# A change to a kernel

A Trainium2 kernel in raw Bass. Each change is traced through the code before it is run; then its result is given, and at the end why.

## The inputs

From the reference program:

~~~python
kernel_name = 'mk_gps_d2_gnn_r16_37ac4c'
~~~

The reference program's inputs, by name, type and shape:

~~~text
x: float32 [3125, 256]
src: int32 [103125]
dst: int32 [103125]
edge_type_8: int32 [103125]
L0_gnn_theta_w: float32 [256, 256]
L0_gnn_theta_b: float32 [256]
L0_gnn_phi_w: float32 [256, 256]
L0_gnn_phi_b: float32 [256]
L0_mix_W_qkv: float32 [256, 768]
L0_mix_b_qkv: float32 [768]
L0_mix_W_out: float32 [256, 256]
L0_mix_b_out: float32 [256]
L0_ffn_Wr: float32 [256, 8]
L0_ffn_br: float32 [8]
L0_ffn_W1: float32 [8, 256, 512]
L0_ffn_b1: float32 [8, 512]
L0_ffn_W2: float32 [8, 512, 256]
L0_ffn_b2: float32 [8, 256]
L0_ffn_gamma: float32 [256]
L0_ffn_beta: float32 [256]
L1_gnn_basis: float32 [4, 256, 256]
L1_gnn_comp: float32 [8, 4]
L1_gnn_loop_w: float32 [256, 256]
L1_gnn_h_bias: float32 [256]
L1_gnn_ln_gamma: float32 [256]
L1_gnn_ln_beta: float32 [256]
L1_mix_W_qkv: float32 [256, 384]
L1_mix_W_out: float32 [128, 256]
L1_mix_b_out: float32 [256]
L1_ffn_gamma: float32 [256]
L1_ffn_beta: float32 [256]
L1_ffn_Wr: float32 [256, 8]
L1_ffn_br: float32 [8]
L1_ffn_W1: float32 [8, 256, 512]
L1_ffn_b1: float32 [8, 512]
L1_ffn_W2: float32 [8, 512, 256]
L1_ffn_b2: float32 [8, 256]
~~~

## The kernel

This version passes the check below. Parts that the changes do not touch are left out, as marked.

~~~python
import concourse.bass as bass
from concourse import mybir
from contextlib import ExitStack
F32 = mybir.dt.float32
I32 = mybir.dt.int32
U32 = mybir.dt.uint32
ALU = mybir.AluOpType
ACT = mybir.ActivationFunctionType
AX = mybir.AxisListType.X
N, D = 3125, 256
NODE_P, NT = 125, 25
GRP = 5
NG = NT // GRP
DK = D // 128
EDGES = 103125
LANES = 128
RING = 16
# ... lines 18 to 20 left out
ROUNDS = STEPS // RING
EMPTY = LANES * STEPS
# ... lines 23 to 29 stand in the diff
LN_EPS = 1e-5
assert NODE_P * NT == N and LANES * STEPS > EDGES and TAIL == RING // 2 and SLOT_BLOCKS % TURN == 0
class Own:
    def __init__(self, eng, sem):
        self.eng, self.sem, self.done = eng, sem, 0
    def step(self, ins):
        ins.then_inc(self.sem, 1)
        self.done = self.done + 1
    def settle(self):
        self.eng.wait_ge(self.sem, self.done)
    def link(self, ins):
        self.step(ins)
        self.settle()
    def loop(self, i, start, per):
        self.base, self.per = self.done, per
        self.done = (i - start) * per + self.base
    def left(self, turns):
        self.done = self.base + turns * self.per
def free(g, u, slots):
    before = slots if u >= slots else GRP - max(w for w in range(GRP) if w % slots == u) + u
# ... lines 50 to 52 left out
def hold(eng, K, sem, value):
    eng.wait_ge(sem, value).then_inc(K.waits_passed, 1)
def variances(nc, K, own, tiles, n, act_asks):
    S, P = K.S[:NODE_P, tiles, :], NODE_P
# ... lines 57 to 64 left out
    P = NODE_P
# ... lines 66 to 71 left out
def setup(nc, K, sem):
# ... lines 73 to 76 left out
    xs_ready, xs_free, xt_psum, xt_free, xt_copied = (sem(n) for n in ("xs_ready", "xs_free", "xt_psum", "xt_free", "xt_copied"))
# ... lines 78 to 80 left out
    P = NODE_P
    PS, A = K.PS, K.arena
# ... lines 83 to 87 left out
    rows = K.G[:, 0:15, :].rearrange("p s d -> p (s d)")[:P, 0:GRP * 768]
    cg = K.arena[:P, 2 * NT * D + STEPS + 256:2 * NT * D + STEPS + 256 + GRP * STEPS].rearrange("p (s k) -> p s k", s=GRP)
    with nc.Block() as block:
        @block.sync
        def _(sp):
            sp.dma_start(dsti, K.in_dst).then_inc(loaded_e, 16)
            for g in range(NG):
                tiles = slice(g * GRP, (g + 1) * GRP)
                sp.dma_start(K.X[:P, tiles, :], K.in_x.rearrange("(p t) d -> p t d", t=NT)[:, tiles, :]).then_inc(loaded_x[g], 16)
# ... lines 97 to 221 left out
        self.base = K.landed_total
# ... lines 223 to 236 left out
def gather_sync(nc, K, sp, L):
    def one(i, steps, first):
        for b in range(steps // HB):
            sp.wait_ge(L.folded, i * RING + HB * (b + 1))
            sp.dma_start(K.hist3[:, bass.ds(i * RING + b * HB, HB), :], K.G[:, b * HB:(b + 1) * HB, :]
                         ).then_inc(L.written[b], 16)
            if steps == RING and b % 2 == 1:
                stage_index(nc, K, sp, L, i + 1, b // 2)
    gather_rounds(sp, one)
def gather_pool(nc, K, pool, L):
    def one(i, steps, first):
        for s in range(steps):
            if s % (RING // 2) == 0:
                hold(pool, K, L.index_staged[s // (RING // 2)], i * 16 + 16)
            if s % HB == 0 and not first:
                hold(pool, K, L.written[s // HB], i * 16)
                hold(pool, K, L.folded, (i - 1) * RING + s + HB + 1)
            if first and s == RING - 1:
                pool.wait_ge(L.folded, 1)
            nc.gpsimd.indirect_dma_start(K.G[:, s, :], None, L.table,
                                         bass.IndirectOffsetOnAxis(ap=K.index_sb[:, s:s + 1], axis=0)
                                         ).then_inc(K.landed[s], 16)
    gather_rounds(pool, one)
def gather_fold(nc, K, v, L, i, steps, first, beside=None):
# ... lines 261 to 274 left out
        last = nc.tensor.transpose(K.PS[:, 0, k * 128:(k + 1) * 128], K.G[:, TAIL - 1, k * 128:(k + 1) * 128], K.ident[:])
# ... lines 276 to 278 left out
        last = nc.tensor.transpose(K.PS[:, 1, k * 128:(k + 1) * 128], K.trail[:, k, 0:LANES], K.ident[:])
# ... lines 280 to 315 left out
def gather0_mix0(nc, K, sem):
# ... lines 317 to 325 left out
    P, PS, A = NODE_P, K.PS, K.arena
    K2 = A[:P, 0:NT * D].rearrange("p (t d) -> p t d", d=D)
    K.dst_part = K2
# ... lines 329 to 335 left out
    wqk = piece(DK * 512).rearrange("p (k n) -> p k n", k=DK)
    wv, wvT, wout = (piece(DK * D).rearrange("p (k n) -> p k n", k=DK) for _ in range(3))
    K.KVW = KVW = piece(DK * D).rearrange("p (k n) -> p k n", k=DK)
    K.wE = wE = piece(DK * 512).rearrange("p (k n) -> p k n", k=DK)
    kvT = piece(DK * D).rearrange("p (k n) -> p k n", k=DK)
    K.trail = piece(DK * (1 + LANES)).rearrange("p (k n) -> p k n", k=DK)
    K.rowE = piece(512)[0:1, :]
# ... lines 343 to 351 left out
    with nc.Block() as block:
# ... lines 353 to 368 left out
        def _(act):
# ... lines 370 to 372 left out
            with act.Fori(0, NG) as g:
                for u in range(GRP):
                    nc.scalar.copy(K.xTs[:, u], K.XT[:, :, bass.ds((g * GRP + u) * P, P)]).then_inc(x_staged, 1)
# ... lines 376 to 393 left out
            with act.Fori(0, NG) as g:
                for u in range(GRP):
                    nc.scalar.copy(K.xTs[:, u], K.XT[:, :, bass.ds((g * GRP + u) * P, P)]).then_inc(x_staged, 1)
# ... lines 397 to 405 left out
            nc.scalar.activation(K.nrm[:, 2:4], K.nrm[:, 0:2], ACT.Sqrt).then_inc(norm_root, 1)
            act.wait_ge(acc_free, NT + GRP)
            act.sem_inc(ae_free, GRP)
            with act.Fori(0, NG) as g:
                for u in range(GRP):
# ... lines 411 to 414 left out
                    nc.scalar.copy(K.xTs[:, u], K.XT[:, :, cols]).then_inc(x_staged, 1)
                    nc.scalar.copy(K.ys[:, u, 0:DK * P].rearrange("p (k n) -> p k n", k=DK), K.Q2T[:, :, cols]).then_inc(q_staged, 1)
                for u in range(GRP):
                    t = g * GRP + u
                    hold(act, K, mix_added, t + 1)
                    nc.scalar.copy(tile_of(K.dst_part, t), PS[:P, u, 0:D]).then_inc(ae_free, 1)
        @block.tensor
        def _(pe):
            pe.wait_ge(centred, 1)
            with pe.Fori(0, NG) as g:
                for u in range(GRP):
                    t = g * GRP + u
                    pe.wait_ge(x_staged, t + 1)
# ... lines 428 to 430 left out
                    nc.tensor.matmul(PS[:P, u, :], K.ones[0:1, 0:P], rowqkv[:, 0:512], start=False, stop=True).then_inc(qk_psum, 1)
                for u in range(GRP):
# ... lines 433 to 435 left out
                    for k in range(DK):
                        last = nc.tensor.transpose(PS[:, 5 + u % 3, k * P:(k + 1) * P], K.xs[:P, u, k * 128:(k + 1) * 128], K.ident[:P, :P])
                    last.then_inc(q2T_psum, 1)
# ... lines 439 to 445 stand in the diff
                    pe.wait_ge(x_staged, t + 1 + NT)
                    pe.wait_ge(v_free, free(g, u, 3))
                    for k in range(DK):
                        nc.tensor.matmul(PS[:P, u % 3, 0:D], K.xTs[:, u, k, :], wv[:, k, :], start=k == 0, stop=False)
                    nc.tensor.matmul(PS[:P, u % 3, 0:D], K.ones[0:1, 0:P], rowqkv[:, 512:768], start=False, stop=True).then_inc(v_psum, 1)
                for u in range(GRP):
                    t = g * GRP + u
                    pe.wait_ge(vk_ready, t + 1)
                    for k in range(DK):
                        nc.tensor.matmul(PS[:, 5, k * D:(k + 1) * D], K.xs[:P, u, k * 128:(k + 1) * 128],
                                         K2[:, bass.ds(t, 1), :].rearrange("p a d -> p (a d)"), start=False, stop=False)
                        last = nc.tensor.matmul(PS[:, 6, k:k + 1], K.ys[:P, u, k * 128:(k + 1) * 128], K.ones[:P, 0:1],
# ... lines 458 to 464 stand in the diff
                    nc.tensor.matmul(PS[:, 3, k * D:(k + 1) * D], wvT[:, d, k * 128:(k + 1) * 128], wout[:, d, :], start=d == 0, stop=d == DK - 1)
# ... lines 466 to 474 left out
            with pe.Fori(0, NG) as g:
                for u in range(GRP):
                    t = g * GRP + u
                    pe.wait_ge(x_staged, t + 1 + 2 * NT)
# ... lines 479 to 481 left out
                    nc.tensor.matmul(PS[:P, u, :], K.ones[0:1, 0:P], K.rowE, start=False, stop=True).then_inc(ae_psum, 1)
# ... lines 483 to 491 left out
        @block.vector
        def _(v):
            own = K.own_v
            own.eng = v
            own.link(nc.vector.memset(K.zeros[:], 0.0))
            own.link(nc.vector.memset(K.G[:, RING - 1, :], 0.0))
            lane_factors(nc, K, own)
            gather_fold(nc, K, v, L, 0, RING, True)
            v.wait_ge(cnt_back, 16)
# ... lines 501 to 523 left out
            nc.vector.tensor_copy(K.nrm[:, 0:2], PS[:, 6, 0:2]).then_inc(kv_copied, 1)
# ... lines 525 to 536 left out
            with v.Fori(0, NG) as g:
                def constant_part(s):
                    u, X = s // 3, K.X[:P]
                    if s % 3 == 0 and u < GRP:
                        t = g * GRP + u
                        v.wait_ge(ae_psum, t + 1)
                        nc.vector.tensor_tensor(tile_of(X, t), tile_of(X, t), PS[:P, u, D:2 * D], ALU.add).then_inc(mix_added, 1)
                def attention_part(s):
                    u, X = s // 3, K.X[:P]
# ... lines 546 to 570 left out
def tile_of(buf, t):
    return buf[:, bass.ds(t, 1), :].rearrange("p a d -> p (a d)")
def col(buf, t):
    return buf[:NODE_P, bass.ds(t, 1)]
def ends0(nc, K, sem):
    m_used, summed = sem("e0_m_used"), sem("e0_summed")
    P, G, X = NODE_P, K.G, K.X[:NODE_P]
    base = list(K.landed_total)
# ... lines 579 to 623 left out
def add_normed_vector(nc, K, v, own, a, gamma, normed):
    P, X = NODE_P, K.X[:NODE_P]
# ... lines 626 to 638 left out
def experts0(nc, K, sem):
# ... lines 640 to 642 left out
     h_psum, h_ready, y_psum, y_free, asks_a, gives_a, asks_x, gives_x, loaded_next, comp_psum) = (sem("f0_" + n) for n in names)
    P, PS, A, XT = NODE_P, K.PS, K.arena, K.XT
# ... lines 645 to 653 left out
    b2 = [piece(D)[:P] for _ in range(2)]
# ... lines 655 to 669 left out
    K.relW = A[:, ARENA - DK * E8 * D:ARENA].rearrange("p (k n) -> p k n", k=DK)
# ... lines 671 to 674 left out
    K.srcf = srcf = Gf[:, 4 * DK * D:4 * DK * D + IC]
# ... lines 676 to 682 left out
    base = list(K.landed_total)
    CAP = -(-N * 5 // (4 * E8))
    with nc.Block() as block:
# ... lines 686 to 780 left out
        def _(v):
# ... lines 782 to 846 left out
            def experts_sum(g):
# ... lines 848 to 851 left out
                hold(v, K, own.sem, own.done)
# ... lines 853 to 856 left out
                for u in range(GRP):
                    t = g * GRP + u
                    hold(v, K, own.sem, own.done)
                    hold(v, K, y_psum, t + 1)
                    nc.vector.tensor_tensor(tile_of(a, t), tile_of(a, t), PS[:P, 5 + u % 3, 0:D], ALU.add).then_inc(y_free, 1)
# ... lines 862 to 867 left out
            def normed_sum(g):
# ... lines 869 to 873 left out
                hold(v, K, own.sem, own.done)
                own.step(nc.vector.tensor_tensor(a[:, tiles, :], a[:, tiles, :], group_rows(gb[:P, 0:D]), ALU.mult))
                hold(v, K, own.sem, own.done)
                own.step(nc.vector.tensor_tensor(K.X[:P, tiles, :], K.X[:P, tiles, :], a[:, tiles, :], ALU.add))
                hold(v, K, own.sem, own.done)
# ... lines 879 to 893 left out
            normed_sum(NG - 1)
# ... lines 895 to 902 stand in the diff
    P, PS, A, XT = NODE_P, K.PS, K.arena, K.XT
    RW = E8 * D
# ... lines 905 to 910 stand in the diff
            group(g, False, False)
        group(NG - 1, False, True)
# ... lines 913 to 920 stand in the diff
                    t = g * GRP + u
                    sp.wait_ge(act_full, t + 1)
                    sp.wait_ge(dve_free, 1 + t)
                    sp.dma_start(K.htab.rearrange("(p t r) d -> p t (r d)", t=NT, r=E8)[:, bass.ds(t, 1), :].rearrange("p a n -> p (a n)"),
                                 H[:, u, :]).then_inc(stored[u], 16)
            for u in range(GRP):
                sp.wait_ge(stored[u], 16 * NG)
            sp.wait_ge(index_stored, 16)
        @block.scalar
        def _(act):
            def staged(t, u):
                hold(act, K, xt_psum, t + 1)
                pt = PS[:, u % 2, 0:DK * P].rearrange("p (k n) -> p k n", k=DK)
                nc.scalar.copy(K.xTs[:, u], pt).then_inc(x_staged, 1)
                nc.scalar.copy(XT[:, :, bass.ds(t * P, P)], pt).then_inc(xt_free, 1)
            def group(g, first, last):
                for u in range(GRP):
                    t = g * GRP + u
                    if not first:
                        act.wait_ge(stored[u], g * 16)
                    for c in range(2):
                        act.wait_ge(chunk_psum[c], t + 1)
                        copied = nc.scalar.copy(H[:, u, c * 512:(c + 1) * 512], PS[:P, 2 + c, :])
                        copied.then_inc(act_free if c == 0 else act_full, 1)
# ... lines 945 to 951 left out
        def _(pe):
            def transposed(t, u, start):
                pe.wait_ge(xs_ready, t + 1)
                if not start:
                    pe.wait_ge(xt_free, t if u == 0 else t - 1)
                for k in range(DK):
                    last_k = nc.tensor.transpose(PS[:, u % 2, k * P:(k + 1) * P], K.xs[:P, u, k * 128:(k + 1) * 128], K.ident[:P, :P])
                last_k.then_inc(xt_psum, 1)
            def group(g, first, last):
                for u in range(GRP):
                    t = g * GRP + u
                    pe.wait_ge(x_staged, t + 1)
                    for c in range(4):
                        if not (first and u == 0):
                            pe.wait_ge((act_free, act_full, staged_free, dve_free)[c], t)
                        for k in range(DK):
                            last_k = nc.tensor.matmul(PS[:P, 2 + c, :], K.xTs[:, u, k, :], W[:, k, c * 512:(c + 1) * 512], start=k == 0, stop=k == DK - 1)
                        last_k.then_inc(chunk_psum[c], 1)
# ... lines 970 to 975 left out
        def _(v):
            def normalised(t, u):
                nc.vector.tensor_scalar(K.xs[:P, u], tile_of(K.X[:P], t), col(K.rstd, t), col(K.nmr, t), ALU.mult, ALU.add).then_inc(xs_ready, 1)
            def group(g, first, last):
                for u in range(GRP):
# ... lines 981 to 984 left out
                    if not first:
                        v.wait_ge(stored[u], g * 16)
                    for c in (2, 3):
                        v.wait_ge(chunk_psum[c], t + 1)
# ... lines 989 to 994 stand in the diff
    names = """loaded x_staged kq_psum kq_free v_psum v_free kq_done max_ready exp_ready kT_psum kT_free acc_free ctx_done
               ctx_ready ctxT_psum ctxT_ready w_psum end_weights q_staged ae_psum ae_free mix_added""".split()
    (loaded, x_staged, kq_psum, kq_free, v_psum, v_free, kq_done, max_ready, exp_ready, kT_psum, kT_free, acc_free, ctx_done,
# ... lines 998 to 1000 left out
    P, PS, A, XT = NODE_P, K.PS, K.arena, K.XT
# ... lines 1002 to 1013 left out
    K.trail = piece(DK * (1 + LANES)).rearrange("p (k n) -> p k n", k=DK)
    kmax, ksum, kfac = piece(1), piece(NT), piece(1)
    K.own_part = piece(NT * D)[:P].rearrange("p (t d) -> p t d", d=D)
# ... lines 1017 to 1021 left out
    with nc.Block() as block:
# ... lines 1023 to 1034 left out
        def _(act):
# ... lines 1036 to 1038 left out
            with act.Fori(0, NG) as g:
                for u in range(GRP):
                    nc.scalar.copy(K.xTs[:, u], XT[:, :, bass.ds((g * GRP + u) * P, P)]).then_inc(x_staged, 1)
                for u in range(GRP):
                    t = g * GRP + u
                    hold(act, K, kq_psum, t + 1)
                    nc.scalar.copy(KQ[:, :, bass.ds(t * P, P)], PS[:, u, 0:2 * P].rearrange("p (a n) -> p a n", a=2)).then_inc(kq_free, 1)
                    hold(act, K, v_psum, t + 1)
                    nc.scalar.copy(tile_of(V, t), PS[:P, 5 + u % 3, 0:128]).then_inc(v_free, 1)
            act.wait_ge(max_ready, 1)
            with act.Fori(0, NG) as g:
# ... lines 1050 to 1054 left out
                for u in range(GRP):
# ... lines 1056 to 1058 left out
                    nc.scalar.copy(K.xs[:P, u, 0:128], PS[:P, u % 3, 0:128]).then_inc(kT_free, 1)
            act.sem_inc(ae_free, GRP)
            with act.Fori(0, NG) as g:
                for u in range(GRP):
                    t = g * GRP + u
                    hold(act, K, ae_free, t + 1)
                    nc.scalar.copy(K.xTs[:, u], XT[:, :, bass.ds(t * P, P)]).then_inc(x_staged, 1)
                    nc.scalar.copy(K.ys[:, u, 128:128 + P], KQ[:, 0, bass.ds(t * P, P)]).then_inc(q_staged, 1)
                for u in range(GRP):
                    t = g * GRP + u
                    hold(act, K, mix_added, t + 1)
                    nc.scalar.copy(tile_of(K.own_part, t), PS[:P, u, 0:D]).then_inc(ae_free, 1)
        @block.tensor
        def _(pe):
            pe.wait_ge(loaded, 16 * len(loads))
            with pe.Fori(0, NG) as g:
                for u in range(GRP):
                    t = g * GRP + u
                    pe.wait_ge(x_staged, t + 1)
# ... lines 1078 to 1084 left out
                    for k in range(DK):
                        last = nc.tensor.matmul(PS[:P, 5 + u % 3, 0:128], K.xTs[:, u, k, :], wqkv[:, k, 256:384], start=k == 0, stop=k == DK - 1)
# ... lines 1087 to 1093 stand in the diff
                    pe.wait_ge(exp_ready, t + 1)
                    pe.wait_ge(kT_free, free(g, u, 3))
                    nc.tensor.transpose(PS[:P, u % 3, 0:128], K.ys[:, u, 0:P], K.ident[:]).then_inc(kT_psum, 1)
                for u in range(GRP):
# ... lines 1098 to 1104 stand in the diff
            nc.tensor.matmul(PS[:, 6, 0:D], ctxT, wout, start=True, stop=True).then_inc(w_psum, 1)
            pe.wait_ge(end_weights, 1)
            with pe.Fori(0, NG) as g:
                for u in range(GRP):
# ... lines 1109 to 1111 left out
                    pe.wait_ge(x_staged, t + 1 + NT)
# ... lines 1113 to 1115 left out
                    nc.tensor.matmul(PS[:P, u, D:2 * D], K.ys[:, u, 128:128 + P], Wmix, start=False, stop=True).then_inc(ae_psum, 1)
# ... lines 1117 to 1119 left out
        def _(v):
# ... lines 1121 to 1135 left out
            v.wait_ge(ctx_done, 1)
# ... lines 1137 to 1150 left out
            with v.Fori(0, NG) as g:
                def mix_part(s):
                    u, X = s // 3, K.X[:P]
                    if s % 3 == 0 and u < GRP:
                        t = g * GRP + u
                        v.wait_ge(ae_psum, t + 1)
                        nc.vector.tensor_tensor(tile_of(X, t), tile_of(X, t), PS[:P, u, D:2 * D], ALU.add).then_inc(mix_added, 1)
# ... lines 1158 to 1164 left out
def ends1(nc, K, sem):
    names = "loaded m_used gelu_done asks gives stats_ready normed".split()
    loaded, m_used, gelu_done, asks, gives, stats_ready, normed = (sem("e1_" + n) for n in names)
    P, G, a = NODE_P, K.G, K.own_part
    base = list(K.landed_total)
    gamma = K.wphi[:, 0, :]
    with nc.Block() as block:
        @block.sync
        def _(sp):
            sp.dma_start(gamma, K.ins["gamma_beta1"][:, 0:D].broadcast_to([128, D])).then_inc(loaded, 16)
# ... lines 1175 to 1178 left out
        def _(act):
            with act.Fori(0, NG) as g:
                for u in range(GRP):
                    t = g * GRP + u
                    hold(act, K, m_used, t + 1)
                    nc.scalar.activation(tile_of(a, t), K.xs[:P, u], ACT.Gelu).then_inc(gelu_done, 1)
# ... lines 1185 to 1188 left out
        def _(v):
# ... lines 1190 to 1193 left out
            with v.Fori(0, NG) as g:
                own.loop(g, 0, GRP)
                for u in range(GRP):
# ... lines 1197 to 1199 left out
                    nc.vector.tensor_tensor(K.xs[:P, u], G[:P, u, :], tile_of(a, t), ALU.add).then_inc(m_used, 1)
# ... lines 1201 to 1208 left out
            add_normed_vector(nc, K, v, own, a, gamma, normed)
    ends_taken(K)
# ... lines 1211 to 1222 stand in the diff
        def piece(n):
            at[0] += n
            assert at[0] <= buf.shape[1]
# ... lines 1226 to 1232 left out
    b2 = piece(E8 * D).rearrange("p (e d) -> p e d", e=E8)
# ... lines 1234 to 1242 left out
    before, rowi = piece(128), piece(128).bitcast(I32)
# ... lines 1244 to 1246 left out
    count, base_row, partf = piece(E8)[:P], piece(E8)[:P], piece(1)
    slotf = piece(NT)[:P]
# ... lines 1249 to 1263 stand in the diff
    big = [(W1[:, :, 0:DK * F], ins["ffn1_W1"].rearrange("(e p) n -> p e n", p=128)),
           (W1[:, :, DK * F:W1_WORDS], ins["ffn1_b1"].rearrange("(e p) n -> p e n", p=128)),
# ... lines 1266 to 1270 left out
    def groups(eng, one):
        with eng.Fori(0, NG // 2) as h:
            one(h * 2, K.xs)
            one(h * 2 + 1, K.ys)
# ... lines 1275 to 1284 stand in the diff
        @block.sync
        def _(sp):
            for dst, src in loads:
                sp.dma_start(dst, src).then_inc(loaded, 16)
# ... lines 1289 to 1298 stand in the diff
            sp.wait_ge(out_stored, 16 * NG)
        @block.gpsimd
        def _(pool):
# ... lines 1302 to 1346 stand in the diff
                    if first and u == 0:
                        transposed(0, 0)
                    if not (last and u == TURN - 1):
                        transposed(j + 1, u + 1)
                    act.wait_ge(h_psum, j + 1)
                    if not (first and u < 2):
                        act.wait_ge(y_psum, j - 1)
                    for f in range(FK):
                        last_f = nc.scalar.activation(hs[u % 2][:, f * 128:(f + 1) * 128], PS[:, 2 + u % 2, f * 128:(f + 1) * 128], ACT.Gelu,
                                                      bias=w1[u % 2][:, DK * F + f:DK * F + f + 1])
                    last_f.then_inc(h_ready, 1)
            turns(act, one)
        @block.tensor
        def _(pe):
            pe.wait_ge(loaded, 16 * len(loads))
# ... lines 1362 to 1373 stand in the diff
                    pe.wait_ge(xt_free, t + 1 + GRP)
                    pe.wait_ge(lg_free, free(g, u, 3))
                    for k in range(DK):
                        last_k = nc.tensor.matmul(PS[:P, 4 + u % 3, 0:E8], K.xTs[:, u, k, :], wr[:, k, :], start=k == 0, stop=k == DK - 1)
                    last_k.then_inc(lg_psum, 1)
# ... lines 1379 to 1384 left out
            def transposed(i, u):
                s = u % TURN
                pe.wait_ge(rows_in[s], 16 * (i + 1 + u // TURN))
# ... lines 1388 to 1394 stand in the diff
                pe.wait_ge(h_ready, j + 1)
                if not (isinstance(j, int) and j < 2):
                    pe.wait_ge(y_out, j - 1)
# ... lines 1398 to 1400 left out
                last_f.then_inc(y_psum, 1)
            def one(i, first, last):
                if first:
                    transposed(0, 0)
                for u in range(TURN):
                    j = i * TURN + u
                    if not (last and u == TURN - 1):
                        transposed(i, u + 1)
                    pe.wait_ge(rowT_ready, j + 1)
                    pe.wait_ge(w1_ready, j + 1)
                    if not (first and u < 2):
                        pe.wait_ge(h_ready, j - 1)
# ... lines 1413 to 1419 stand in the diff
            turns(pe, one)
            output(SLOT_BLOCKS - 1, SLOT_BLOCKS - 1)
        @block.vector
        def _(v):
            own = K.own_v
            own.eng = v
            link = own.link
            norm_stats(nc, K, v, own, asks, gives)
# ... lines 1428 to 1433 stand in the diff
            link(nc.vector.tensor_scalar(before, rowf, partf, None, ALU.is_gt))
            v.wait_ge(loaded, 16 * len(loads))
            v.sem_inc(lg_free, GRP)
            def logits(g):
# ... lines 1438 to 1444 stand in the diff
                for u in range(GRP):
                    t = g * GRP + u
                    own.step(nc.vector.tensor_scalar(buf[:P, u], tile_of(K.X[:P], t), col(K.rstd, t), col(K.nmr, t), ALU.mult, ALU.add))
# ... lines 1448 to 1464 stand in the diff
            def largest(m, pick):
# ... lines 1466 to 1505 left out
            for k, pick in enumerate((pick1, pick2)):
                link(nc.vector.tensor_tensor(pick, pick, pos, ALU.mult))
                link(nc.vector.tensor_reduce(slotf, pick, AX, ALU.add))
                nc.vector.tensor_copy(slot_i[:, k, :], slotf).then_inc(slots_ready, 1)
                v.wait_ge(slots_ready, k + 1)
            link(nc.vector.tensor_tensor(block_cmp, blocks_upto[0:1].unsqueeze(1).broadcast_to([1, SLOT_BLOCKS, E8]),
                                         rowf[0:1, 0:SLOT_BLOCKS].unsqueeze(2).broadcast_to([1, SLOT_BLOCKS, E8]), ALU.is_le))
# ... lines 1513 to 1518 stand in the diff
                return v.value_load(expert_i[0:1, bass.ds(j, 1)], min_val=0, max_val=E8 - 1)
# ... lines 1520 to 1531 stand in the diff
                    weights(0, 0)
                for u in range(TURN):
                    j = i * TURN + u
                    if not (last and u == TURN - 1):
# ... lines 1536 to 1554 stand in the diff
    with ctx:
        def sb(name, shape, dt=F32):
            return ctx.enter_context(nc.sbuf_tensor(name, shape, dt))
        def sem(name):
            return nc.alloc_semaphore(name)
        def dram(name, shape, dt=F32):
            return nc.dram_tensor(name, shape, dt).ap()
# ... lines 1562 to 1568 stand in the diff
        K.pen = sb("pen", [128, STEPS])
        K.arena = sb("arena", [128, ARENA])
        K.xs = sb("xs", [128, GRP, D])
        K.xTs = sb("xTs", [128, GRP, DK, NODE_P])
        K.S = sb("S", [128, NT, 6])
        K.t1, K.t2, K.t3, K.std, K.rstd, K.nmr = (sb(n, [128, NT]) for n in ("t1", "t2", "t3", "std", "rstd", "nmr"))
# ... lines 1575 to 1584 stand in the diff
        K.index_sb = sb("index_sb", [128, RING], I32)
        K.nodei, K.lane_i, K.end_i = (sb(n, [128, NT], I32) for n in ("nodei", "lane_i", "end_i"))
        K.goes_on, K.first_i = sb("goes_on", [128, 4]), sb("first_i", [128, 1], I32)
        K.parti = sb("parti", [128, 1], I32)
        K.zero, K.eps = sb("zero", [128, 1]), sb("eps", [128, 1])
        K.ones, K.ident = sb("ones", [128, 128]), sb("ident", [128, 128])
        K.edge_rows = sb("edge_rows_sb", [128, 2, LANES])
        K.lane_keep, K.lane_pen = sb("lane_keep", [128, LANES]), sb("lane_pen", [128, LANES])
        K.wB, K.wphi, K.wtheta = (sb(n, [128, DK, D]) for n in ("wB", "wphi", "wtheta"))
        K.PS = ctx.enter_context(nc.psum_tensor("PS", [128, 8, 512], F32))
        K.pT = lambda u: K.PS[:, u % 4, 0:DK * NODE_P].rearrange("p (k n) -> p k n", k=DK)
        K.pB = lambda u: K.PS[:NODE_P, 4 + u % 3, 0:D]
        K.landed = [sem(f"landed{s}") for s in range(RING)]
        K.landed_total = [16 * GRP if s < GRP else 0 for s in range(RING)]
        K.dve_own, K.waits_passed = sem("dve_own"), sem("waits_passed")
        K.dstf_dram = dram("dstf_dram", [LANES, STEPS])
        K.cnt_dram = dram("cnt_dram", [N + 1])
        K.btab2 = dram("btab", [N, D])
        K.btab = K.btab2.rearrange("(p t) d -> p t d", t=NT)
        wk = lambda name: ins[name].rearrange("(k p) n -> p k n", p=128)
        K.early_loads = [(K.wphi[:], wk("phi_wT")), (K.wtheta[:], wk("theta_wT"))]
        K.hist = dram("hist", [LANES * STEPS + 1, D])
        K.hist3 = K.hist[0:LANES * STEPS, :].rearrange("(p k) d -> p k d", k=STEPS)
        K.in_src = ins["src"]
# ... lines 1609 to 1657 left out
~~~

## The check

Each version is built for the chip and then run in the instruction-level simulator with its race detector on. The run must end, and the outputs must be finite and agree with the reference within bounds. A version can fail by a data race, a semaphore race, a deadlock, NaN or inf, wrong values, a read of memory that it has not written, or a refusal by the build. The simulator fills memory that was never written with NaN and refuses most reads of bytes that still belong to an earlier tile. The race detector takes semaphore waits and drains, with what follows from them, as order. Queue order serves between TensorE's matmuls and transposes, except in the row-tile case below; on another engine it does not order a compute instruction's write after an earlier compute instruction's read, whatever the distance. It also counts as data races, when nothing orders them, two engines on one PSUM bank and 32-partition quadrant, reads included; two matmuls from different row tiles of one tiling mode into one bank and quadrant; and two Pool instructions in which different Q7 cores both read or both write the same 16 partitions, the cores being counted from each operand's start partition. A wait on an engine's compute instruction covers its earlier compute instructions. Most reads of SBUF or PSUM bytes last written under another tensor's name are refused, padding included.

## Change 1, to the kernel above

~~~diff
--- before.py
+++ after.py
@@ -23,7 +23,9 @@
 E8, F = 8, 512
 FK = F // 128
 BLOCK = 128
-TURN = 4
+TURN = 8
+RING_T = 4
+ROW = D + 1
 SLOT_BLOCKS = (2 * N + E8 * (BLOCK - 1)) // BLOCK
 BIG = 1e30
 ARENA = 19968
@@ -439,7 +441,7 @@
             pe.wait_ge(q2T_free, NT + GRP)
             pe.sem_inc(acc_free, GRP)
             for bank in (5, 6):
-                nc.tensor.matmul(PS[:, bank, :], K.zeros[:, 0:128], wqk[:, 0, :], start=True, stop=False)
+                nc.tensor.matmul(PS[:, bank, :], K.zeros[:], wqk[:, 0, :], start=True, stop=False)
             with pe.Fori(0, NG) as g:
                 for u in range(GRP):
                     t = g * GRP + u
@@ -458,7 +460,7 @@
                                                 start=False, stop=False)
                     last.then_inc(acc_free, 1)
             for bank in (5, 6):
-                last = nc.tensor.matmul(PS[:, bank, :], K.zeros[:, 0:128], wqk[:, 0, :], start=False, stop=True)
+                last = nc.tensor.matmul(PS[:, bank, :], K.zeros[:], wqk[:, 0, :], start=False, stop=True)
             last.then_inc(kv_done, 1)
             for k in range(DK):
                 for d in range(DK):
@@ -895,8 +897,8 @@
     for s in range(8):
         K.landed_total[s] += 16
 def relations(nc, K, sem):
-    names = "xs_ready xt_psum xt_free x_staged act_free dve_free act_full index_stored staged_free".split()
-    (xs_ready, xt_psum, xt_free, x_staged, act_free, dve_free, act_full, index_stored, staged_free) = (
+    names = "empty_ready xs_ready xt_psum xt_free x_staged act_free dve_free act_full index_stored staged_free".split()
+    (empty_ready, xs_ready, xt_psum, xt_free, x_staged, act_free, dve_free, act_full, index_stored, staged_free) = (
         sem("r_" + n) for n in names)
     chunk_psum = [sem(f"r_chunk_psum{c}") for c in range(4)]
     stored = [sem(f"r_stored{u}") for u in range(GRP)]
@@ -905,6 +907,7 @@
     W = K.relW
     H = A[:P, 0:GRP * RW].rearrange("p (s n) -> p s n", s=GRP)
     assert GRP * RW <= ARENA - DK * RW
+    empty = K.ys[:].rearrange("p s d -> p (s d)")[:, 0:RING_T * ROW].rearrange("p (s d) -> p s d", d=ROW)
     def groups(eng, group):
         group(0, True, False)
         with eng.Fori(1, NG - 1) as g:
@@ -913,8 +916,10 @@
     with nc.Block() as block:
         @block.sync
         def _(sp):
-            sp.dma_start(K.slots.rearrange("(j p) d -> p j d", p=BLOCK), K.zeros[:].unsqueeze(1).broadcast_to([BLOCK, SLOT_BLOCKS, D])
-                         ).then_inc(K.slots_zeroed, 16)
+            sp.wait_ge(empty_ready, RING_T)
+            for s in range(RING_T):
+                sp.dma_start(K.slots.rearrange("(a s p) d -> p a s d", s=RING_T, p=BLOCK)[:, :, s, :],
+                             empty[:, s:s + 1, :].broadcast_to([BLOCK, SLOT_BLOCKS // RING_T, ROW])).then_inc(K.slots_empty, 16)
             sp.dma_start(K.index1, K.srcf.bitcast(I32)).then_inc(index_stored, 16)
             with sp.Fori(0, NG) as g:
                 for u in range(GRP):
@@ -989,6 +994,12 @@
                         nc.vector.tensor_copy(H[:, u, c * 512:(c + 1) * 512], PS[:P, 2 + c, :]).then_inc(staged_free if c == 2 else dve_free, 1)
             for u in range(GRP):
                 normalised(u, u)
+            own = K.own_v
+            own.eng = v
+            own.link(nc.vector.memset(empty, 0.0))
+            own.link(nc.vector.tensor_copy(K.nrm[:, 4:5], K.parti[:]))
+            for s in range(RING_T):
+                nc.vector.tensor_scalar(empty[:, s, D:ROW].bitcast(I32), K.nrm[:, 4:5], float(2 * N + s * BLOCK), None, ALU.add).then_inc(empty_ready, 1)
             groups(v, group)
 def gather1_mix1(nc, K, sem):
     L = K.pass1 = Pass(K, sem, "sum", K.htab, K.index1, K.keep, ALU.mult, ALU.add, K.lane_keep, 0.0)
@@ -1087,7 +1098,7 @@
                     last.then_inc(v_psum, 1)
             pe.wait_ge(kq_free, NT + GRP)
             pe.sem_inc(acc_free, GRP)
-            nc.tensor.matmul(PS[:, 4, 0:128], K.zeros[:, 0:128], K.ones[:], start=True, stop=False)
+            nc.tensor.matmul(PS[:, 4, 0:128], K.zeros[:], K.ones[:], start=True, stop=False)
             with pe.Fori(0, NG) as g:
                 for u in range(GRP):
                     t = g * GRP + u
@@ -1098,7 +1109,7 @@
                     t = g * GRP + u
                     pe.wait_ge(kT_free, t + 1 + GRP)
                     nc.tensor.matmul(PS[:, 4, 0:128], K.xs[:P, u, 0:128], tile_of(V, t), start=False, stop=False).then_inc(acc_free, 1)
-            nc.tensor.matmul(PS[:, 4, 0:128], K.zeros[:, 0:128], K.ones[:], start=False, stop=True).then_inc(ctx_done, 1)
+            nc.tensor.matmul(PS[:, 4, 0:128], K.zeros[:], K.ones[:], start=False, stop=True).then_inc(ctx_done, 1)
             pe.wait_ge(ctx_ready, 1)
             nc.tensor.transpose(PS[:, 5, 0:128], ctx, K.ident[:]).then_inc(ctxT_psum, 1)
             pe.wait_ge(ctxT_ready, 1)
@@ -1211,12 +1222,13 @@
 def experts1(nc, K, sem):
     names = """loaded loaded_big consts asks gives xs_ready xt_psum xt_free x_staged br_psum lg_psum lg_free rows_kept
                exp_asks exp_gives picks_ready prefix_psum slots_ready rowT_psum rowT_ready w1_ready h_psum h_ready y_psum y_out
-               first_added out_ready out_stored""".split()
+               first_added out_ready out_stored ids_ready""".split()
     (loaded, loaded_big, consts, asks, gives, xs_ready, xt_psum, xt_free, x_staged, br_psum, lg_psum, lg_free, rows_kept,
      exp_asks, exp_gives, picks_ready, prefix_psum, slots_ready, rowT_psum, rowT_ready, w1_ready, h_psum, h_ready, y_psum, y_out,
-     first_added, out_ready, out_stored) = (sem("f1_" + n) for n in names)
+     first_added, out_ready, out_stored, ids_ready) = (sem("f1_" + n) for n in names)
     rows_in = [sem(f"f1_rows_in{u}") for u in range(TURN)]
     stored = [sem(f"f1_stored{u}") for u in range(TURN)]
+    ys_in = [sem(f"f1_ys_in{g}") for g in range(NG)]
     P, PS = NODE_P, K.PS
     def pieces(buf):
         at = [0]
@@ -1249,15 +1261,17 @@
     slot_i = K.ranki[:].rearrange("p t e -> p (t e)")[:P, 0:2 * NT].rearrange("p (k t) -> p k t", k=2)
     expert_f, expert_i = K.lane_pen[0:1, 0:SLOT_BLOCKS], K.edge_rows[0:1, 0, 0:SLOT_BLOCKS].bitcast(I32)
     gamma_beta = K.wphi[:].rearrange("p k n -> p (k n)")
-    rows_node = K.XTraw[:P].rearrange("p (t d) -> p t d", d=D)
-    ys_node = K.XTraw[:P, 0:2 * GRP * D].rearrange("p (s d) -> p s d", d=D)
+    rows_node = K.XTraw[:P].rearrange("p (t d) -> p t d", d=ROW)
+    ids = rows_node[:, :, D].bitcast(I32)
+    rows = [K.XTraw[:, s * ROW:(s + 1) * ROW] for s in range(TURN)]
+    ys_node = K.arena[:P, 0:2 * NT * D].rearrange("p (k t d) -> p k t d", k=2, d=D)
     G = K.G[:].rearrange("p s d -> p (s d)")
     w1 = [G[:, s * W1_WORDS:(s + 1) * W1_WORDS] for s in range(2)]
     hs = [G[:, 2 * W1_WORDS + s * F:2 * W1_WORDS + (s + 1) * F] for s in range(2)]
-    xT = [K.xTs[:].rearrange("p u k n -> p (u k n)")[:, s * D:(s + 1) * D] for s in range(TURN)]
+    xT = [K.xTs[:].rearrange("p u k n -> p (u k n)")[:, s * D:(s + 1) * D] for s in range(RING_T)]
     m1, m2, mi, ee = K.t1[:P], K.t2[:P], K.t3[:P], K.std[:P]
     scattered = K.landed[RING - 1]
-    scattered_base, base = K.landed_total[RING - 1], list(K.landed_total)
+    scattered_base = K.landed_total[RING - 1]
     ins = K.ins
     loads = [(wr, ins["ffn1_Wr"].rearrange("(k p) e -> p k e", p=128)), (br, ins["ffn1_br"]),
              (gamma_beta, ins["gamma_beta2"].broadcast_to([128, 2 * D]))]
@@ -1275,10 +1289,9 @@
         one(NG - 1, K.xs)
     block_of = lambda table, j: table[bass.ds(j * BLOCK, BLOCK), :]
     TURNS = SLOT_BLOCKS // TURN
-    def turns(eng, one, peeled=1):
-        for i in range(peeled):
-            one(i, i == 0, False)
-        with eng.Fori(peeled, TURNS - 1) as i:
+    def turns(eng, one):
+        one(0, True, False)
+        with eng.Fori(1, TURNS - 1) as i:
             one(i, False, False)
         one(TURNS - 1, False, True)
     with nc.Block() as block:
@@ -1289,10 +1302,19 @@
             for dst, src in big:
                 sp.dma_start(dst, src).then_inc(loaded_big, 16)
             sp.wait_ge(scattered, scattered_base + 16 * 2 * NT)
-            with sp.Fori(0, TURNS) as i:
+            for u in range(TURN):
+                sp.dma_start(rows[u], block_of(K.slots, u)).then_inc(rows_in[u], 16)
+            with sp.Fori(1, TURNS) as i:
                 for u in range(TURN):
-                    sp.wait_ge(xt_psum, NT + GRP - TURN + i * TURN + u + 1)
-                    sp.dma_start(K.xs[:, u, :], block_of(K.slots, i * TURN + u)).then_inc(rows_in[u], 16)
+                    sp.wait_ge(stored[u], i * 16)
+                    sp.dma_start(rows[u], block_of(K.slots, i * TURN + u)).then_inc(rows_in[u], 16)
+            for u in range(TURN):
+                sp.wait_ge(stored[u], 16 * TURNS)
+            for g in range(NG):
+                for k in range(2):
+                    sp.dma_start(ys_node[:, k, g * GRP:(g + 1) * GRP, :],
+                                 K.node_ys[k * N:(k + 1) * N, :].rearrange("(p t) d -> p t d", t=NT)[:, g * GRP:(g + 1) * GRP, :]
+                                 ).then_inc(ys_in[g], 16)
             for g in range(NG):
                 sp.wait_ge(out_ready, GRP * (g + 1))
                 sp.dma_start(K.out3[:, g * GRP:(g + 1) * GRP, :], K.X[:P, g * GRP:(g + 1) * GRP, :]).then_inc(out_stored, 16)
@@ -1302,45 +1324,38 @@
             nc.gpsimd.iota(K.ranki[:P], pattern=[[0, NT], [-1, E8]], base=E8, channel_multiplier=0).then_inc(consts, 1)
             nc.gpsimd.iota(rowi, pattern=[[1, 128]], base=0, channel_multiplier=0).then_inc(consts, 1)
             pool.wait_ge(rows_kept, NG)
-            pool.wait_ge(K.slots_zeroed, 16)
+            pool.wait_ge(K.slots_empty, 16 * RING_T)
             for k in range(2):
                 pool.wait_ge(slots_ready, k + 1)
+                pool.wait_ge(ids_ready, k + 1)
                 for t in range(NT):
                     nc.gpsimd.indirect_dma_start(K.slots, bass.IndirectOffsetOnAxis(ap=slot_i[:, k, t:t + 1], axis=0),
                                                  rows_node[:, t, :], None).then_inc(scattered, 16)
             with pool.Fori(0, TURNS) as i:
                 for u in range(TURN):
-                    pool.wait_ge(y_out, i * TURN + u + 1)
-                    pool.dma_start(block_of(K.slot_ys, i * TURN + u), K.ys[:, u, :]).then_inc(stored[u], 16)
-            for u in range(TURN):
-                pool.wait_ge(stored[u], 16 * TURNS)
-            for t in range(NT):
-                for k in range(2):
-                    s = 2 * (t % GRP) + k
-                    if t >= GRP:
-                        pool.wait_ge(out_ready if k else first_added, t - GRP + 1)
-                    nc.gpsimd.indirect_dma_start(ys_node[:, s, :], None, K.slot_ys,
-                                                 bass.IndirectOffsetOnAxis(ap=slot_i[:, k, t:t + 1], axis=0)).then_inc(K.landed[s], 16)
+                    hold(pool, K, y_out, i * TURN + u + 1)
+                    nc.gpsimd.indirect_dma_start(K.node_ys, bass.IndirectOffsetOnAxis(ap=rows[u][:, D:ROW].bitcast(I32), axis=0),
+                                                 K.ys[:, u % RING_T, :], None).then_inc(stored[u], 16)
         @block.scalar
         def _(act):
             act.wait_ge(asks, 1)
             nc.scalar.activation(K.std[:P], K.t3[:P], ACT.Sqrt).then_inc(gives, 1)
             act.sem_inc(xt_free, GRP)
-            def front(g, rows):
+            def front(g, buf):
                 for u in range(GRP):
                     t = g * GRP + u
                     act.wait_ge(lg_psum, t + 1)
                     act.wait_ge(xt_psum, t + 1 + GRP)
                     nc.scalar.copy(K.xTs[:, u].rearrange("p k n -> p (k n)"), PS[:, u % 4, 0:DK * P]).then_inc(xt_free, 1)
                 hold(act, K, xs_ready, g + 1)
-                nc.scalar.copy(rows_node[:, bass.ds(g * GRP, GRP), :], rows[:P]).then_inc(rows_kept, 1)
+                nc.scalar.copy(rows_node[:, bass.ds(g * GRP, GRP), 0:D], buf[:P]).then_inc(rows_kept, 1)
             groups(act, front)
             act.wait_ge(exp_asks, 1)
             nc.scalar.activation(ee, m2, ACT.Exp).then_inc(exp_gives, 1)
             act.wait_ge(lg_free, NT + GRP)
             def transposed(j, u):
                 act.wait_ge(xt_psum, NT + GRP + j + 1)
-                nc.scalar.copy(xT[u % TURN], PS[:, u % 2, 0:D]).then_inc(rowT_ready, 1)
+                nc.scalar.copy(xT[u % RING_T], PS[:, u % 2, 0:D]).then_inc(rowT_ready, 1)
             def one(i, first, last):
                 for u in range(TURN):
                     j = i * TURN + u
@@ -1362,12 +1377,12 @@
             nc.tensor.matmul(PS[:, 7, 0:E8], K.ones[0:1, :], br, start=True, stop=True).then_inc(br_psum, 1)
             pe.sem_inc(xt_psum, GRP)
             pe.sem_inc(lg_psum, GRP)
-            def front(g, rows):
+            def front(g, buf):
                 pe.wait_ge(xs_ready, g + 1)
                 for u in range(GRP):
                     pe.wait_ge(xt_free, free(g, u, 4))
                     for k in range(DK):
-                        last_k = nc.tensor.transpose(PS[:, u % 4, k * P:(k + 1) * P], rows[:P, u, k * 128:(k + 1) * 128], K.ident[:P, :P])
+                        last_k = nc.tensor.transpose(PS[:, u % 4, k * P:(k + 1) * P], buf[:P, u, k * 128:(k + 1) * 128], K.ident[:P, :P])
                     last_k.then_inc(xt_psum, 1)
                 for u in range(GRP):
                     t = g * GRP + u
@@ -1388,7 +1403,7 @@
                 if i is not None and not (isinstance(i, int) and i * TURN + u < 2):
                     pe.wait_ge(rowT_ready, i * TURN + u - 1)
                 for k in range(DK):
-                    last_k = nc.tensor.transpose(PS[:, u % 2, k * 128:(k + 1) * 128], K.xs[:, s, k * 128:(k + 1) * 128], K.ident[:])
+                    last_k = nc.tensor.transpose(PS[:, u % 2, k * 128:(k + 1) * 128], rows[s][:, k * 128:(k + 1) * 128], K.ident[:])
                 last_k.then_inc(xt_psum, 1)
             def output(j, u):
                 e = pe.value_load(expert_i[0:1, bass.ds(j, 1)], min_val=0, max_val=E8 - 1)
@@ -1413,7 +1428,7 @@
                     for f in range(FK):
                         for k in range(DK):
                             last_k = nc.tensor.matmul(PS[:, 2 + u % 2, f * 128:(f + 1) * 128], w1[u % 2][:, k * F + f * 128:k * F + (f + 1) * 128],
-                                                      xT[u][:, k * 128:(k + 1) * 128], start=k == 0, stop=k == DK - 1)
+                                                      xT[u % RING_T][:, k * 128:(k + 1) * 128], start=k == 0, stop=k == DK - 1)
                     last_k.then_inc(h_psum, 1)
                     if not (first and u == 0):
                         output(j - 1, u + 1)
@@ -1428,6 +1443,7 @@
             v.wait_ge(br_psum, 1)
             link(nc.vector.tensor_copy(brB, PS[:P, 7, 0:E8]))
             v.wait_ge(consts, 2)
+            nc.vector.tensor_copy(ids, K.nodei[:P]).then_inc(ids_ready, 1)
             link(nc.vector.tensor_copy(rank, K.ranki[:P]))
             link(nc.vector.tensor_copy(rowf, rowi))
             link(nc.vector.tensor_copy(partf, K.parti[:]))
@@ -1438,7 +1454,7 @@
                 for u in range(GRP):
                     hold(v, K, lg_psum, g * GRP + u + 1 + GRP)
                     nc.vector.tensor_tensor(tile_of(lgs, g * GRP + u), PS[:P, 4 + u % 3, 0:E8], brB, ALU.add).then_inc(lg_free, 1)
-            def rows(g, buf, first):
+            def front(g, buf, first):
                 if not first:
                     v.wait_ge(xt_psum, g * GRP)
                     hold(v, K, rows_kept, g - 1)
@@ -1448,17 +1464,17 @@
                 own.settle()
                 own.link(nc.vector.tensor_tensor(buf[:P], buf[:P], spread_group(gamma_beta[:, 0:D]), ALU.mult))
                 nc.vector.tensor_tensor(buf[:P], buf[:P], spread_group(gamma_beta[:, D:2 * D]), ALU.add).then_inc(xs_ready, 1)
-            rows(0, K.xs, True)
-            rows(1, K.ys, True)
+            front(0, K.xs, True)
+            front(1, K.ys, True)
             with v.Fori(1, NG // 2) as h:
                 own.loop(h, 1, 2 * (GRP + 1))
                 logits(h * 2 - 2)
-                rows(h * 2, K.xs, False)
+                front(h * 2, K.xs, False)
                 logits(h * 2 - 1)
-                rows(h * 2 + 1, K.ys, False)
+                front(h * 2 + 1, K.ys, False)
             own.left(NG // 2 - 1)
             logits(NG - 3)
-            rows(NG - 1, K.xs, False)
+            front(NG - 1, K.xs, False)
             logits(NG - 2)
             logits(NG - 1)
             v.wait_ge(lg_free, NT + GRP)
@@ -1513,6 +1529,8 @@
             link(nc.vector.tensor_reduce(expert_f, block_cmp, AX, ALU.add))
             link(nc.vector.tensor_scalar(expert_f, expert_f, float(E8 - 1), None, ALU.min))
             nc.vector.tensor_copy(expert_i, expert_f).then_inc(slots_ready, 1)
+            v.wait_ge(scattered, scattered_base + 16 * NT)
+            nc.vector.tensor_scalar(ids, K.node[:P], float(N), None, ALU.add).then_inc(ids_ready, 1)
             v.wait_ge(slots_ready, 3)
             v.wait_ge(loaded_big, 16 * len(big))
             def expert_of(j):
@@ -1520,12 +1538,14 @@
             def weights(j, u):
                 e = expert_of(j)
                 nc.vector.tensor_copy(w1[u % 2], W1[:, bass.ds(e, 1), :].rearrange("p a n -> p (a n)")).then_inc(w1_ready, 1)
-            def result(j, u):
-                e = expert_of(j)
-                hold(v, K, y_psum, j + 1)
-                if not (isinstance(j, int) and j < TURN):
-                    hold(v, K, stored[u % TURN], (j - u % TURN) * (16 // TURN))
-                nc.vector.tensor_tensor(K.ys[:, u % TURN, :], PS[:, 4 + u % 2, 0:D], b2[:, bass.ds(e, 1), :].rearrange("p a d -> p (a d)"),
+            def result(i, u):
+                e = expert_of(i * TURN + u)
+                hold(v, K, y_psum, i * TURN + u + 1)
+                if u >= RING_T:
+                    hold(v, K, stored[u - RING_T], i * 16 + 16)
+                elif not (isinstance(i, int) and i == 0):
+                    hold(v, K, stored[u + RING_T], i * 16)
+                nc.vector.tensor_tensor(K.ys[:, u % RING_T, :], PS[:, 4 + u % 2, 0:D], b2[:, bass.ds(e, 1), :].rearrange("p a d -> p (a d)"),
                                         ALU.add).then_inc(y_out, 1)
             def one(i, first, last):
                 if first:
@@ -1536,19 +1556,20 @@
                         if not (first and u == 0):
                             hold(v, K, h_ready, j)
                         weights(j + 1, u + 1)
-                    if not (first and u == 0):
-                        result(j - 1, TURN + u - 1)
-            turns(v, one, 2)
-            result(SLOT_BLOCKS - 1, SLOT_BLOCKS - 1)
-            with v.Fori(0, NG) as g:
+                    if u:
+                        result(i, u - 1)
+                    elif not first:
+                        result(i - 1, TURN - 1)
+            turns(v, one)
+            result(TURNS - 1, TURN - 1)
+            for g in range(NG):
+                v.wait_ge(ys_in[g], 32)
                 for k, (weight, done) in enumerate(((m1, first_added), (m2, out_ready))):
-                    for u in range(GRP):
-                        t, s = g * GRP + u, 2 * u + k
-                        X = tile_of(K.X[:P], t)
-                        hold(v, K, K.landed[s], g * 16 + 16 + base[s])
+                    for t in range(g * GRP, (g + 1) * GRP):
                         if k:
-                            hold(v, K, first_added, t + 1)
-                        nc.vector.scalar_tensor_tensor(X, ys_node[:, s, :], weight[:, bass.ds(t, 1)], X, ALU.mult, ALU.add).then_inc(done, 1)
+                            v.wait_ge(first_added, t + 1)
+                        nc.vector.scalar_tensor_tensor(K.X[:P, t, :], ys_node[:, k, t, :], weight[:, t:t + 1], K.X[:P, t, :],
+                                                       ALU.mult, ALU.add).then_inc(done, 1)
 def program(nc, out, ins):
     K = Names()
     ctx = ExitStack()
@@ -1562,7 +1583,7 @@
         K.ins = ins
         K.in_x, K.in_dst = ins["x"], ins["dst"]
         K.X = sb("X", [128, NT, D])
-        K.XTraw = sb("XT", [128, NT * D])
+        K.XTraw = sb("XT", [128, NT * ROW])
         K.XT = K.XTraw[:, 0:DK * N].rearrange("p (k n) -> p k n", k=DK)
         K.G = sb("G", [128, RING, D])
         K.keep = sb("keep", [128, STEPS])
@@ -1575,10 +1596,10 @@
         K.node, K.lane, K.inlane, K.cnt_le, K.cnt_lt = (sb(n, [128, NT]) for n in ("node", "lane", "inlane", "cnt_le", "cnt_lt"))
         K.q2sum, K.k2sum, K.q4sum, K.kscale, K.qscale = (sb(n, [128, NT]) for n in ("q2sum", "k2sum", "q4sum", "kscale", "qscale"))
         K.nrm, K.junk, K.neutral = sb("nrm", [128, 8]), sb("junk", [128, D]), sb("neutral", [1, D])
-        K.zeros, K.ys = sb("zeros", [128, D]), sb("ys", [128, GRP, D])
+        K.zeros, K.ys = sb("zeros", [128, 128]), sb("ys", [128, GRP, D])
         K.ranki = sb("ranki", [128, NT, E8], I32)
-        K.slots, K.slot_ys = dram("slots", [SLOT_BLOCKS * BLOCK, D]), dram("slot_ys", [SLOT_BLOCKS * BLOCK, D])
-        K.slots_zeroed = sem("slots_zeroed")
+        K.slots, K.node_ys = dram("slots", [SLOT_BLOCKS * BLOCK, ROW]), dram("node_ys", [2 * N + RING_T * BLOCK, D])
+        K.slots_empty = sem("slots_empty")
         K.htab = dram("htab", [N * E8, D])
         K.index1 = dram("index1", [LANES, STEPS + RING - TAIL], I32)
         K.out3 = out.rearrange("(p t) d -> p t d", t=NT)
~~~

### Trace

Step 1. The diff in order:
- Constants: `TURN = 8`, `RING_T = 4`, `ROW = 257`. SLOT_BLOCKS = 7266 // 128 = 56.
- `K.zeros` shrinks to [128,128], and its matmul operands follow.
- relations: semaphore `empty_ready`; view `empty` over `K.ys`; four SP fills of `K.slots` on `K.slots_empty`; Vector writes `empty` and `K.nrm[:, 4:5]`.
- experts1 names: `ids_ready`, `ys_in`; `rows` and `ids` in XTraw; `ys_node` in the arena; `xT` ring of 4.
- `turns` peels one trip; SP loads `rows[u]`, later `ys_node`.
- Pool scatters results to `K.node_ys` by the ids carried in the rows; the result gathers are gone.
- ACT and PE: renames, `0:D`, `rows[s]`, `u % RING_T`.
- Vector: two `ids` writes, new `result`, new unrolled ending.
- program: XTraw 6425 words, `slots` [7168,257], `node_ys` [6762,256].

Step 2. Shapes. 56 % 8 = 0, so TURNS = 7 and the assert holds. `"(a s p) d -> p a s d"` gives a = 14; the destination [128,14,257] matches the broadcast of `empty[:, s:s+1, :]`. `empty` takes 4*257 = 1028 of the 1280 words of `K.ys`. XTraw holds 25*257 = 6425 ≥ 6250 words. SBUF gains 100 bytes in XTraw and loses 512 in zeros. `ys_node` needs 12800 words of 19968.

Step 3. Empty ids. `memset(empty, 0.0)` is linked, then `nrm[:, 4:5]` from `K.parti` is linked, then four adds write 2N + s*128 + p. The largest is 6250 + 384 + 127 = 6761, the last row of `node_ys`. SP waits for `empty_ready` 4, which covers the memset as well. The writes are to SBUF with 4-byte types, so they are legal.

Step 4. When does the fill finish reading `empty`? The read is `sp.dma_start(..., empty[:, s:s + 1, :].broadcast_to(...)).then_inc(K.slots_empty, 16)`. The DMA waits that SP makes afterwards in relations: `stored[u]`, 16*NG, and `index_stored`, 16. Neither belongs to a fill. `slots_empty` is a new name, so no untouched omitted line waits on it; its only wait is `pool.wait_ge(K.slots_empty, 16 * RING_T)` in experts1.
The source used to be `K.zeros`, constant data, for which this late wait was enough. The source is now `K.ys`, a work buffer. Who writes it next? In gather1_mix1, in the printed lines, ACT runs `nc.scalar.copy(K.ys[:, u, 128:128 + P], KQ[...])`. For u = 0 that is flat words 128 to 252, inside `empty[:, 0]`; for u = 1 it is words 384 to 508, inside `empty[:, 1]`. The four fills' semaphores are not waited for before this write.

Step 5. Does something else order it? The end of a block may bring the engines together, but a DMA's reads are not an engine's instructions; the code itself ends blocks with explicit DMA waits such as `sp.wait_ge(index_stored, 16)`. Could the later DMAs on the SP queue stand in for the fills? The Trainium skill's "DMA: Bandwidth & Descriptors" says that completion is not FIFO per issuing engine and that the ordering an author has is each DMA's completion semaphore. It also says that a semaphore write is strongly ordered behind earlier writes of its SDMA engine. The index1 store has 128 lanes outermost, so it may use all 16 engines and make stale bytes unlikely on the chip. The check counts semaphore waits and what follows from them, and no early wait names `slots_empty`. The read of `empty` and ACT's write of `K.ys` therefore stand unordered. `front(1, K.ys, True)` in experts1 writes the same bytes, also without such a wait on Vector.

Step 6. Other places: ids in the first scatter. Vector copies `K.nodei` into `ids` (`ids_ready` 1), and Pool waits for it. ACT's rows go to `0:D`, so the words are disjoint. The second write waits for `scattered_base + 16 * NT`; Pool cannot issue a k = 1 scatter before `ids_ready` 2, so the 400 increments can only be the first 25 scatters. No circular wait arises: Pool's first pass needs `slots_ready` 1 and `ids_ready` 1, both given earlier. Whether `K.nodei` and `K.node` are intact by then lies in omitted lines.

Step 7. Row ring. `rows[u]` for u = 0 to 7 is loaded after all 50 scatters. At i = 1, block 8 waits for `stored[0]` 16, so the scatter of block 0, which read its ids, is finished; its transposes precede it through `rowT_ready`, `h_psum`, `y_psum` and `y_out`. At i = 6 the wait is 96. PE's wait for u+1 = 8 is `rows_in[0]`, 16*(i+2), which matches SP's count.

Step 8. Result ring. result(0,4) waits for `stored[0]` 16; result(1,0) waits for `stored[4]` 16; result(6,7) waits for `stored[3]` 112. Each frees `K.ys[:, u % 4]` four blocks back. Dump rows repeat for blocks j and j+4; the same hold, then `y_out`, then Pool's wait puts the second scatter after the first. Within one scatter the ids differ. Pool's need is always an earlier `y_out`, so nothing hangs.

Step 9. `xT` of four. ACT writes slot (j+1) % 4 after waiting for `h_psum` j, which covers the matmuls of block j-1, hence j-3. This closes.

Step 10. Ending. SP waits for every `stored[u]` 112 before it loads `ys_node`; by then all weight and `b2` reads are done. `ys_in[g]` 32 is the full count of both DMAs. Vector's second add waits for `first_added` t+1 before it touches the same X tile. Rows 0 to 6249 of `node_ys` are all written, given that every pick has a slot.

Step 11. Weighing. The experts1 changes close on the printed waits. The fault is the source of the four fills: `K.ys` is reused by gather1_mix1 with no wait on `slots_empty`. It is met before experts1 and does not depend on timing for a detector that follows waits. The forecast is a data race between the DMA reads of `empty` and a later engine's write to `K.ys`. The remaining doubt is whether the wait for a later DMA of the queue is taken to cover the fills.

Verdict before the run: it fails with a data race (chance of passing: 27 in 100).

### Result

The version passed the check.

## Why change 1 passed

A near version failed with a data race:

~~~text
RaceCondition: Single-core race (core 0)
WRITE(node_ys) without proper synchronization with prior op WRITE(node_ys) that updates f1_stored4 to 112, but this WRITE only waited on f1_stored4 >= 96 since its last clear or decrement (1 increments before that are not counted). Both are SDMA packets (numbered per (queue, engine) ring, over the whole run, in the order their producers registered them): prior is packet #1805 on SWDGE queue 0 (qPoolDynamic) engine 8; current is packet #1806 on SWDGE queue 0 (qPoolDynamic) engine 8: same ring (engine 8), but no packet from #1805 up to (not including) #1806 carries DMB or WB, and a bit on the la [cut]
[cut]
~~~

From that version to this one (the hunks that bear on the fault; 8 others are left out):

~~~diff
--- before.py
+++ after.py
@@ -495,7 +496,5 @@
             own = K.own_v
             own.eng = v
-            own.link(nc.vector.memset(K.empty_row[:], 0.0))
-            own.link(nc.vector.tensor_copy(K.nrm[:, 4:5], K.parti[:]))
-            own.link(nc.vector.tensor_scalar(K.empty_row[:, D:ROW].bitcast(I32), K.nrm[:, 4:5], float(2 * N), None, ALU.add))
+            own.link(nc.vector.memset(K.zeros[:], 0.0))
             own.link(nc.vector.memset(K.G[:, RING - 1, :], 0.0))
             lane_factors(nc, K, own)
@@ -909,4 +908,5 @@
     H = A[:P, 0:GRP * RW].rearrange("p (s n) -> p s n", s=GRP)
     assert GRP * RW <= ARENA - DK * RW
+    empty = K.ys[:].rearrange("p s d -> p (s d)")[:, 0:RING_T * ROW].rearrange("p (s d) -> p s d", d=ROW)
     def groups(eng, group):
         group(0, True, False)
@@ -917,6 +917,8 @@
         @block.sync
         def _(sp):
-            sp.dma_start(K.slots.rearrange("(j p) d -> p j d", p=BLOCK), K.empty_row[:].unsqueeze(1).broadcast_to([BLOCK, SLOT_BLOCKS, ROW])
-                         ).then_inc(K.slots_zeroed, 16)
+            sp.wait_ge(empty_ready, RING_T)
+            for s in range(RING_T):
+                sp.dma_start(K.slots.rearrange("(a s p) d -> p a s d", s=RING_T, p=BLOCK)[:, :, s, :],
+                             empty[:, s:s + 1, :].broadcast_to([BLOCK, SLOT_BLOCKS // RING_T, ROW])).then_inc(K.slots_empty, 16)
             sp.dma_start(K.index1, K.srcf.bitcast(I32)).then_inc(index_stored, 16)
             with sp.Fori(0, NG) as g:
@@ -993,4 +995,10 @@
             for u in range(GRP):
                 normalised(u, u)
+            own = K.own_v
+            own.eng = v
+            own.link(nc.vector.memset(empty, 0.0))
+            own.link(nc.vector.tensor_copy(K.nrm[:, 4:5], K.parti[:]))
+            for s in range(RING_T):
+                nc.vector.tensor_scalar(empty[:, s, D:ROW].bitcast(I32), K.nrm[:, 4:5], float(2 * N + s * BLOCK), None, ALU.add).then_inc(empty_ready, 1)
             groups(v, group)
 def gather1_mix1(nc, K, sem):
@@ -1590,8 +1597,8 @@
         K.q2sum, K.k2sum, K.q4sum, K.kscale, K.qscale = (sb(n, [128, NT]) for n in ("q2sum", "k2sum", "q4sum", "kscale", "qscale"))
         K.nrm, K.junk, K.neutral = sb("nrm", [128, 8]), sb("junk", [128, D]), sb("neutral", [1, D])
-        K.empty_row, K.ys = sb("empty_row", [128, ROW]), sb("ys", [128, GRP, D])
+        K.zeros, K.ys = sb("zeros", [128, 128]), sb("ys", [128, GRP, D])
         K.ranki = sb("ranki", [128, NT, E8], I32)
-        K.slots, K.node_ys = dram("slots", [SLOT_BLOCKS * BLOCK, ROW]), dram("node_ys", [2 * N + BLOCK, D])
-        K.slots_zeroed = sem("slots_zeroed")
+        K.slots, K.node_ys = dram("slots", [SLOT_BLOCKS * BLOCK, ROW]), dram("node_ys", [2 * N + RING_T * BLOCK, D])
+        K.slots_empty = sem("slots_empty")
         K.htab = dram("htab", [N * E8, D])
         K.index1 = dram("index1", [LANES, STEPS + RING - TAIL], I32)
~~~

The riskiest place is the dump rows of `K.node_ys`, where the unfilled slots of each block scatter. In the near version every empty slot carried `float(2 * N)` plus its partition. Two neighbouring blocks with unfilled slots therefore wrote the same rows. In its message the earlier write brings `f1_stored4` to 112, which is block 6*8+4 = 52. The later one had waited only for 96, so it is likely block 53. The message finds no barrier between the packets, and the skill's DMA page says that one ring does not order two writes.

Here `float(2 * N + s * BLOCK)` and the `"(a s p) d -> p a s d"` fill give block j the dump set j mod 4, in a table of `2 * N + RING_T * BLOCK` rows. Only blocks a multiple of four apart share rows. For those, Vector's `hold(v, K, stored[u - RING_T], i * 16 + 16)`, or `stored[u + RING_T]` at `i * 16`, comes before `y_out`, on which Pool waits before its scatter. Block 53 thus follows block 49 by `stored[1]` at 112.

The deciding rule, from the skill page, is that the ordering a kernel author has between two DMA writes is a wait on the first one's completion semaphore; the message shows that the shared ring did not replace it.

On a chip. No chip run of this version is shown, and a pass in the simulator leaves that open.

The trace in hindsight. Steps 4 and 5 went wrong. They assumed that `empty` stays unprotected because no early wait names `slots_empty`. Step 5 itself quoted `sp.wait_ge(index_stored, 16)` and the strongly ordered increment, then set them aside. The four fills and the index store each have 128 as slowest dimension on both sides, so by the skill's rule each uses all 16 engines. The index store is issued later on the same queue. The DMA page says that an engine's increment lands after its earlier writes, and that a later completion means earlier reads have finished. A full 16 thus covers the fills' reads of `K.ys` before SP leaves the block. That the checker credited exactly this chain is likely; no message shows it. Step 5's remark on `front(1, K.ys, True)` falls with it, and so does the data race that step 11 forecast.

Step 8 did close the real risk for blocks four apart. It did not say that neighbours are safe because their dump sets differ, though step 3 had the numbers.

To carry over. When a DMA's source becomes a reused buffer, check whether a later awaited DMA of that queue uses every engine of the first before calling its reads unordered. When scatters send padding to dump rows, check that scatters in flight together have separate rows.
